# A change to a kernel

A Trainium2 kernel in raw Bass. Each change is traced through the code before it is run; then its result is given, and at the end why.

## The inputs

From the reference program:

~~~python
kernel_name = 'mk_decoder_preln_d1_seqx_r4_1d4873'
~~~

The reference program's inputs, by name, type and shape:

~~~text
x: float32 [8, 256, 256]
ctx_1024: float32 [8, 256, 256]
L0_attn_W_K: float32 [256, 256]
L0_attn_W_V: float32 [256, 256]
L0_attn_W1: float32 [64, 256]
L0_attn_W2: float32 [256, 64]
L0_attn_m1: float32 [64, 256]
L0_attn_m2: float32 [256, 64]
L0_xattn_Wq: float32 [256, 256]
L0_xattn_bq: float32 [256]
L0_xattn_Wk: float32 [256, 256]
L0_xattn_bk: float32 [256]
L0_xattn_Wv: float32 [256, 256]
L0_xattn_bv: float32 [256]
L0_ffn_Wqkv: float32 [6, 256, 3072]
L0_ffn_q_scale: float32 [6, 64]
L0_ffn_k_scale: float32 [6, 64]
L0_ffn_Wo: float32 [6, 1024, 256]
L0_ffn_ln_g: float32 [6, 256]
L0_ffn_ln_b: float32 [6, 256]
L0_ffn_W1: float32 [6, 256, 1364]
L0_ffn_b1: float32 [6, 1364]
L0_ffn_W2: float32 [6, 682, 256]
L0_ffn_b2: float32 [6, 256]
~~~

## The kernel

This version passes the check below. Parts that the changes do not touch are left out, as marked.

~~~python
import concourse.bass as bass
from concourse import mybir
from contextlib import ExitStack
FP32 = mybir.dt.float32
FP32R = mybir.dt.float32r
ALU = mybir.AluOpType
ACT = mybir.ActivationFunctionType
AXIS_X = mybir.AxisListType.X
P = 128
BATCH, TOKENS, DIM = 8, 256, 256
TILES = TOKENS // P
HALVES = DIM // P
MEMORY = 64
DEPTH, HEADS, HEAD_DIM, WINDOW = 6, 16, 64, 64
INNER = HEADS * HEAD_DIM
FFN = int(DIM * 4 * 2 / 3)
FFN_TILES = (FFN + P - 1) // P
FFN_REST = FFN - (FFN_TILES - 1) * P
# ... lines 19 to 23 left out
PAIRS = HEADS // 2
GROUPS = 2
GROUP_HEADS = HEADS // GROUPS
GROUP = GROUP_HEADS * HEAD_DIM
QUAD_HEADS = 4
FULL = FFN - FFN_REST
GATE_REST = 64
REST_AGAIN = GATE_REST - FFN_REST
REST_ROWS = GATE_REST + FFN_REST + FFN_REST - REST_AGAIN
REST_PLACES = ((0, 0, FFN_REST), (1, FFN_REST, GATE_REST), (0, GATE_REST, GATE_REST + FFN_REST), (1, GATE_REST + FFN_REST, REST_ROWS))
# ... lines 34 to 40 stand in the diff
WEIGHT_LOADS = (32, 64, 80, 112, 112, 128)
LAYER_COLS = (HALVES * 3 * GROUP, HALVES * 3 * GROUP, PAIRS * DIM, HALVES * FFN, HALVES * FFN, FFN_TILES * DIM)
COLS_UPTO = [sum(LAYER_COLS[:blk]) for blk in range(len(LAYER_COLS) + 1)]
SLOT_CHUNKS, CHUNK_PIECES = 2, 2
LAYER_CHUNKS = SLOT_CHUNKS * (BATCH - 2)
# ... lines 46 to 101 stand in the diff
def is_filled(n, item):
    kind = item[0]
    if kind in ("unit", "turn"):
# ... lines 105 to 111 stand in the diff
    at, slots = RING_FILLS.index((item, half)), 0
    j = at
    while slots > -3:
        j -= 1
        if j < 0:
            j, slots = j + len(RING_FILLS), slots - 1
        if RING_BANK[j] == RING_BANK[at] and (not isinstance(n, int) or is_filled(n + slots, RING_FILLS[j][0])):
            return n + slots, RING_FILLS[j]
    return None
def wait(eng, semaphore, value):
    if not isinstance(value, int) or value > 0:
        eng.wait_ge(semaphore, value)
def wait_apart(eng, semaphore, value, passed):
    eng.wait_ge(semaphore, value)
    eng.sem_inc(passed, 1)
class Slot:
    def __init__(self, n, layer=0, attend=True, ffn=True, late=True, early=True,
                 late_layer=None, early_layer=None, switch=None, next_batch=None, ffn_batch=None, chunk=None):
        self.n, self.layer, self.attend, self.ffn, self.late, self.early = n, layer, attend, ffn, late, early
# ... lines 131 to 134 left out
        self.last = isinstance(layer, int) and layer == DEPTH - 1
        self.next_batch, self.ffn_batch = next_batch, ffn_batch
    def first_head(self, k):
        return HEADS * self.n + QUAD_HEADS * k
    def does(self, item):
        kind = item[0]
# ... lines 141 to 147 stand in the diff
            return self.late if item[1] else self.early
        if kind == "input":
            return self.early
        return self.ffn
def run_slots(eng, slot):
    slot(Slot(-1, attend=False, ffn=False, late=False, next_batch=0))
# ... lines 154 to 163 left out
    last = DEPTH - 1
    slot(Slot(STEPS - 1, last, early=False, ffn_batch=BATCH - 2))
    slot(Slot(STEPS, last, attend=False, late=False, early=False, ffn_batch=BATCH - 1))
class Weights:
    STAGING = (SLOT_CHUNKS + 1) * CHUNK
    def __init__(self, nc, ctx, D):
        def two(name, shape):
            return [ctx.enter_context(nc.sbuf_tensor(f"{name}{part}", shape, FP32R)) for part in range(2)]
# ... lines 172 to 175 left out
        self.down = two("w_down", [P, FFN_TILES - 1, DIM])
        self.rest = ctx.enter_context(nc.sbuf_tensor("w_rest", [P, DIM], FP32R))
        self.rest_moved = ctx.enter_context(nc.semaphore("w_rest_moved"))
        self.staging = ctx.enter_context(nc.sbuf_tensor("staging", [P, self.STAGING], FP32))
        self.loaded, self.high, self.low = (ctx.enter_context(nc.semaphore(name)) for name in ("w_loaded", "w_high", "w_low"))
        self.raw_loaded, self.chunk_high, self.chunk_low = (ctx.enter_context(nc.semaphore(name))
                                                            for name in ("raw_loaded", "chunk_high", "chunk_low"))
        self.chunk_stored = ctx.enter_context(nc.semaphore("chunk_stored"))
        self.fetched = [ctx.enter_context(nc.semaphore(f"w_fetched{blk}")) for blk in range(len(LAYER_COLS))]
    def staged(self, blk):
# ... lines 186 to 191 left out
        at = 0 if blk == 3 else HALVES * 3 * GROUP - HALVES * FFN
        return self.staging[:, at:at + HALVES * FFN].rearrange("p (k n) -> p k n", k=HALVES)
    def split_views(self, blk):
# ... lines 195 to 199 left out
        if blk < 5:
            pieces = []
            at, rest = (FULL, 2 * FULL + GATE_REST) if blk == 3 else (0, 2 * FULL)
# ... lines 203 to 208 left out
        last, rest = FFN_TILES - 2, s[0:REST_ROWS, FFN_TILES - 1]
        return pieces + [[(s[:, last], self.down[0][:, last], self.down[1][:, last]),
                          (rest, self.rest[0:REST_ROWS], rest.bitcast(FP32R))]]
    def move_rest(self, sp):
        sp.wait_ge(self.low, LAYER_PIECES)
        low = self.staged(len(LAYER_COLS) - 1)[:, FFN_TILES - 1]
# ... lines 215 to 217 left out
    def stage(self, sp, blk):
# ... lines 219 to 227 left out
        elif blk < 5:
            cols = slice(FFN, 2 * FFN) if blk == 3 else slice(0, FFN)
# ... lines 230 to 232 left out
    def split_high(self, act, blk, piece):
# ... lines 234 to 237 left out
    def split_low(self, eng, blk, piece):
        eng.wait_ge(self.high, PIECES_UPTO[blk] + piece + 1)
        for raw, high, low in self.split_views(blk)[piece]:
# ... lines 241 to 266 left out
    def fetch(self, sp, blk, layer):
        sp.wait_ge(self.chunk_stored, layer * (LAYER_CHUNKS * 32) + LAYER_CHUNKS * 32 + 1)
        for part in range(2):
            cols = self.D["w_parts"][layer, part].rearrange("p c n -> p (c n)")[:, COLS_UPTO[blk]:COLS_UPTO[blk + 1]]
# ... lines 271 to 290 left out
        self.D, self.half = D, half
        self.x = [gates[:, TILES * j:TILES * j + TILES, :] for j in range(self.COUNT - 1)] + [res[:]]
        self.st = []
        at = HALVES * 3 * GROUP
# ... lines 295 to 303 left out
        self.passed = ctx.enter_context(nc.semaphore("last_passed"))
# ... lines 305 to 337 left out
def front(nc, T, D, W, N):
    with ExitStack() as ctx:
        def sb(name, shape, dt=FP32):
            return ctx.enter_context(nc.sbuf_tensor(name, shape, dt))
        def sem(name):
            return ctx.enter_context(nc.semaphore(name))
# ... lines 344 to 358 left out
        qT = [sb(f"fqT{j}", [P, HALVES, TOKENS]) for j in range(QUAD)]
# ... lines 360 to 362 left out
        pr = xnT
# ... lines 364 to 372 left out
        bank = [[ctx.enter_context(nc.psum_tensor(f"fb{j}{i}", [P, 2, DIM], FP32)) for i in range(2)]
                for j in range(QUAD - 1)]
# ... lines 375 to 382 left out
        turned, turned_out = sem("f_turned"), sem("f_turned_out")
# ... lines 384 to 387 left out
        score_ready, top, shift = sem("f_score_ready"), sem("f_top"), sem("f_shift")
        probs, inverse = sem("f_probs"), sem("f_inverse")
        probs_turned, probs_out = sem("f_probs_turned"), sem("f_probs_out")
        cross_ready, cross_added = sem("f_cross_ready"), sem("f_cross_added")
        x2_stored, y_stored = sem("f_x2_stored"), sem("f_y_stored")
        passed = sem("f_passed")
# ... lines 394 to 584 left out
                    pool.tensor_tensor(rstd[j][:], mv[j][:, :, 1], T["half"][:, 0:TILES], ALU.pow).then_inc(root, 1)
# ... lines 586 to 591 left out
        def _(dve):
# ... lines 593 to 629 left out
            for i in range(QUADS):
# ... lines 631 to 653 left out
                def add_cross(j):
                    k = i * QUAD + j
                    dve.wait_ge(cross_ready, k + 1)
                    dve.wait_ge(inverse, k + 1)
# ... lines 658 to 674 left out
def layers(nc, T, D, W, N):
    with ExitStack() as ctx:
        def sb(name, shape, dt=FP32):
            return ctx.enter_context(nc.sbuf_tensor(name, shape, dt))
        def sem(name):
            return ctx.enter_context(nc.semaphore(name))
        w_qkv, w_out, w_up, w_down = W.qkv, W.out, W.up, W.down
        params = sb("params", [P, 2 * FFN_TILES + 2 * HALVES])
        b_down = sb("b_down", [P, DIM])
        qk_scales = sb("qk_scales", [P, 2, 2, HEAD_DIM // 2])
        tables = sb("tables", [P, 4, TILES, HEAD_DIM])
        y_in = T["y_in"]
        xT = [sb(f"xT{s}", [P, HALVES, TOKENS + 2], FP32R) for s in range(2)]
        sums_sq = sb("sums_sq", [P, 4, GROUP_HEADS])
        query_scale = sb("query_scale", [P, TILES, HEADS])
        with_cos = sb("with_cos", [P, 4, GROUP])
        with_sin = sb("with_sin", [P, 4, GROUP])
        qT = sb("qT", [P, PAIRS, TOKENS])
# ... lines 693 to 702 stand in the diff
        ln_mv = sb("ln_mv", [P, TILES, 2])
        ln_rstd = sb("ln_rstd", [P, TILES])
        xn = sb("xn", [P, TILES, DIM])
        xnT = [sb(f"nT{s}", [P, HALVES, TOKENS], FP32R) for s in range(2)]
# ... lines 707 to 714 stand in the diff
        cleared, mid_loaded = sem("cleared"), [sem(f"mid_loaded{g}") for g in range(GROUPS)]
        y_loaded, res_loaded, y_stored = T["y_loaded"], sem("res_loaded"), sem("y_stored")
        input_filled, input_read, input_split = sem("input_filled"), sem("input_read"), sem("input_split")
        unit_filled, unit_read = ([sem(f"{name}{g}") for g in range(GROUPS)] for name in ("unit_filled", "unit_read"))
        turn_filled, turn_read = ([sem(f"{name}{g}") for g in range(GROUPS)] for name in ("turn_filled", "turn_read"))
        squares_summed, floored, parts_ready = sem("squares_summed"), sem("floored"), sem("parts_ready")
        query_added = sem("query_added")
        rotated, pool_step, tables_loaded, row_cleared = sem("rotated"), sem("pool_step"), sem("tables_loaded"), sem("row_cleared")
        scores_ready, scores_masked, exp_done = sem("scores_ready"), sem("scores_masked"), sem("exp_done")
        sums_inverted, probs_scaled = sem("sums_inverted"), [sem(f"probs_scaled{j}") for j in range(2)]
        probs_turned, probsT_copied, mixed = sem("probs_turned"), sem("probsT_copied"), sem("mixed")
        out_high, out_split = sem("out_high"), sem("out_split")
        attn_projected, acc_read, shifted = sem("attn_projected"), sem("acc_read"), sem("shifted")
        ln_stated, ln_moments, ln_root, ln_done = sem("ln_stated"), sem("ln_moments"), sem("ln_root"), sem("ln_done")
        ln_floor = sem("ln_floor")
        xn_turned, xn_read, gate_filled, gate_read = sem("xn_turned"), sem("xn_read"), sem("gate_filled"), sem("gate_read")
        value_filled, value_read, rest_read = sem("value_filled"), sem("value_read"), sem("rest_read")
        rest_high, rest_low, rest_moved = sem("rest_high"), sem("rest_low"), sem("rest_moved")
# ... lines 733 to 735 left out
        passed = sem("passed")
        block = ctx.enter_context(nc.Block())
        ident, mask, half, gates, res = T["ident"], T["mask"], T["half"], T["gates"], T["res"]
        def as_tiles(seq):
            return seq.rearrange("(t p) d -> p t d", p=P)
        def bank(item, half=0):
            return ring[bank_of(item, half)]
        def wide_bank(item):
            return bank(item)[:].rearrange("p (k n) -> p k n", k=2)
# ... lines 745 to 748 left out
        def values_made(m, g):
            return m * 6 + VALUES_DONE[g]
# ... lines 751 to 757 left out
        def _(sp):
            def load_tables(layer):
                wait(sp, parts_ready, layer * (BATCH * ROTATIONS))
# ... lines 761 to 765 left out
            def load_mid(m, g):
                sp.wait_ge(unit_read[g], values_made(m, g))
                cols = slice(g * GROUP, (g + 1) * GROUP)
# ... lines 769 to 777 left out
            def slot(s):
# ... lines 779 to 823 left out
                if s.ffn:
                    sp.wait_ge(rest_high, f + 1)
                    at = 0
# ... lines 827 to 840 left out
                if s.ffn:
                    wait(sp, acc_read, f * 2 + 2 + 1)
# ... lines 843 to 846 left out
            sp.sem_inc(y_stored, 1)
            sp.sem_inc(W.chunk_stored, 1)
            for blk in range(len(LAYER_COLS) - 1):
                sp.sem_inc(W.fetched[blk], 1)
# ... lines 851 to 853 left out
        def _(pe):
            PASSES = ((0, 0), (1, 0), (0, 1))
            def bank_free(s, item, half=0):
                before = fill_before(s.n, item, half)
                if before is None:
                    return
                n, (item, half) = before
                kind, f = item[0], n - 1
                if kind == "unit":
                    g, u = item[1:]
                    m = n if g else n + 1
                    if u < 4:
                        pe.wait_ge(parts_ready, rotation(m, g, u))
                    else:
                        pe.wait_ge(unit_read[g], unit_fill(m, g, u))
                elif kind == "turn":
                    g, u = item[1:]
                    pe.wait_ge(turn_read[g], turn_fill(n if g else n + 1, g, u))
                elif kind == "input":
                    pe.wait_ge(input_read, (n + 1) * HALVES + half + 1)
                    pe.wait_ge(input_split, (n + 1) * HALVES + half + 1)
# ... lines 875 to 880 stand in the diff
                    pe.wait_ge(rest_read, f + 1)
                elif kind == "gate":
                    pe.wait_ge(gate_read, f * 3 + item[1] + 1)
                else:
                    pe.wait_ge(value_read, f * 3 + item[1] + 1)
            def dense(s, item):
                n, kind = s.n, item[0]
                f = n - 1
                if kind == "input":
                    m = n + 1
                    pe.wait_ge(y_loaded, m * 16 + 16)
                    for h in range(HALVES):
                        bank_free(s, item, h)
                        for t in range(TILES):
                            last = pe.transpose(bank(item, h)[:, t * P:(t + 1) * P], y_in[:, t, h * P:(h + 1) * P], ident[:])
                        last.then_inc(input_filled, 1)
                elif kind == "unit":
# ... lines 898 to 913 left out
                elif kind == "turn":
# ... lines 915 to 921 left out
                    for p in range(4):
                        cols = slice(p * P, (p + 1) * P)
# ... lines 924 to 944 left out
                elif kind in ("gate", "value"):
# ... lines 946 to 952 left out
                    for k in range(1 if kind == "value" and i == 2 else 2):
                        col = (2 * i + k) * P + (FULL if kind == "gate" else 0)
                        for h in range(HALVES):
                            for a, w in PASSES:
                                last = pe.matmul(wide_bank(item)[:, k, :], w_up[w][:, h, col:col + P], xnT[a][:, h, :],
                                                 start=(h == 0 and (a, w) == PASSES[0]), stop=(h == HALVES - 1 and (a, w) == PASSES[-1]))
                    last.then_inc(gate_filled if kind == "gate" else value_filled, 1)
                elif kind == "down":
# ... lines 961 to 970 left out
                    if i == 2:
                        pe.wait_ge(rest_low, f + 1)
                        pe.wait_ge(rest_moved, f * 32 + 32)
                        for t in range(TILES):
                            last = pe.matmul(acc[:, t, :], rest_parts[0:REST_ROWS, t * P:(t + 1) * P], W.rest[0:REST_ROWS, :],
# ... lines 976 to 992 stand in the diff
            def turn_pair(s, item):
                k, j = item[1:]
# ... lines 995 to 1012 stand in the diff
                    pe.matmul(o[:, P:P + WINDOW], v_mid[:, cols], pT[:, P:P + WINDOW], start=True, stop=True)
                for o, cols, pT in heads:
                    pe.matmul(o[:, P + WINDOW:TOKENS], v[:, 1, cols], pT[:, P + WINDOW:TOKENS], start=True, stop=True).then_inc(mixed, 1)
            def slot(s):
                if isinstance(s.n, int) and s.n == -1:
                    pe.wait_ge(W.low, LAYER_PIECES)
                for item in PE_ORDER:
                    if not s.does(item):
# ... lines 1021 to 1031 stand in the diff
                        dense(s, item)
            pe.sem_inc(h_used, 1)
            run_slots(pe, slot)
        @block.scalar
        def _(act):
            def dense(s, item):
                n, kind = s.n, item[0]
                f = n - 1
                if kind == "input":
                    m = n + 1
                    for h in range(HALVES):
                        act.wait_ge(input_filled, m * HALVES + h + 1)
                        act.copy(xT[0][:, h, h:h + TOKENS], bank(item, h)[:, 0:TOKENS]).then_inc(input_read, 1)
                elif kind == "unit":
# ... lines 1046 to 1048 left out
                    if u < 4:
# ... lines 1050 to 1053 left out
                        act.activation(with_sin[:, u, :], bank(item)[:], ACT.Square, scale=1.0 if u % 2 else 1.0 / QK_SCALE).then_inc(unit_read[g], 1)
                    else:
                        wait(act, mixed, m * HEADS - HEADS + GROUP_HEADS * (g + 1) if not (isinstance(m, int) and m == 0) else 0)
                        act.copy(v[:, u - 4, g * GROUP:(g + 1) * GROUP], bank(item)[:]).then_inc(unit_read[g], 1)
                elif kind == "turn":
# ... lines 1059 to 1061 left out
                    wait(act, scores_ready, m * HEADS - HEADS + GROUP_HEADS * (g + 1) if not (isinstance(m, int) and m == 0) else 0)
                    dst = (kT if u % 2 else qT)[:, 4 * g:4 * g + 4, (u // 2) * P:(u // 2 + 1) * P]
                    act.copy(dst, bank(item)[:].rearrange("p (a b) -> p a b", a=4)).then_inc(turn_read[g], 1)
                elif kind == "norm_turn":
                    act.wait_ge(xn_turned, f + 1)
                    act.wait_ge(params_loaded, s.layer * 32 + 32)
                    at = 2 * FFN_TILES
                    for h in range(HALVES):
                        last = act.activation(xn[:, h, :], wide_bank(item)[:, h, :], ACT.Identity, bias=params[:, at + HALVES + h:at + HALVES + h + 1],
                                              scale=params[:, at + h:at + h + 1])
                    last.then_inc(xn_read, 1)
                    act.wait_ge(xn_read, f + 1)
                    act.copy(xnT[0][:], xn[:]).then_inc(xn_high, 1)
                elif kind == "gate":
                    i = item[1]
                    act.wait_ge(gate_filled, f * 3 + i + 1)
                    if i == 0 and isinstance(n, int) and n == 1:
                        act.wait_ge(N.y_stored, N.COUNT * 16)
                    if i == 0:
                        wait(act, h_low, f * 3 + 1)
                    for k in range(2):
                        j = 2 * i + k
                        rows = slice(0, P) if j < FFN_TILES - 1 else slice(GATE_REST, GATE_REST + FFN_REST)
                        last = act.activation(gates[rows, j, :], wide_bank(item)[rows, k, :], ACT.Gelu,
                                              bias=params[rows, FFN_TILES + j:FFN_TILES + j + 1])
                    last.then_inc(gate_read, 1)
                elif kind == "value":
                    i = item[1]
                    act.wait_ge(value_read, f * 3 + i + 1)
                    wait(act, h_used, f * 3 + i + 1)
                    tiles = min(2, FFN_TILES - 1 - 2 * i)
                    act.copy(hT[0][:, 0:tiles, :], gates[:, 2 * i:2 * i + tiles, :]).then_inc(h_high, 1)
                elif kind == "rest_high":
# ... lines 1095 to 1112 stand in the diff
                last.then_inc(probs_scaled[j], 1)
            def copy_turned(s, item):
# ... lines 1115 to 1128 stand in the diff
                for item in ACT_ORDER:
# ... lines 1130 to 1136 stand in the diff
                            copy_turned(s, item)
# ... lines 1138 to 1144 stand in the diff
        @block.gpsimd
        def _(pool):
            pool.memset(xn[0:1, 0, P:DIM], 0.0).then_inc(row_cleared, 1)
            for part in range(2):
                pool.memset(xT[part][:, 1, 0:1].bitcast(FP32), 0.0).then_inc(cleared, 1)
            def dense(s, item):
                n, kind = s.n, item[0]
                f = n - 1
                if kind == "rotate":
# ... lines 1154 to 1156 left out
                    wait_apart(pool, squares_summed, k, passed)
# ... lines 1158 to 1160 left out
                    if u % 2 == 0:
                        wait(pool, scores_masked, m * HEADS - HEADS + GROUP_HEADS * (g + 1) if not (isinstance(m, int) and m == 0) else 0)
                    if u % 2 == 0:
                        pool.tensor_tensor(query_scale[:, u // 2, g * GROUP_HEADS:(g + 1) * GROUP_HEADS], sums_sq[:, u, :],
                                           half[:, 0:GROUP_HEADS], ALU.pow).then_inc(rotated, 1)
# ... lines 1166 to 1173 left out
                elif kind == "norm_stats":
                    wait_apart(pool, ln_moments, f + 1, passed)
                    pool.tensor_scalar(ln_mv[:, :, 1], ln_mv[:, :, 1], EPS, None, ALU.add).then_inc(ln_floor, 1)
                    pool.wait_ge(ln_floor, f + 1)
                    pool.tensor_tensor(ln_rstd[:], ln_mv[:, :, 1], half[:, 0:TILES], ALU.pow).then_inc(ln_root, 1)
# ... lines 1179 to 1203 left out
        def _(dve):
            def build_tables(layer):
                dve.wait_ge(scales_loaded, layer * 16 + 16)
                dve.wait_ge(tables_loaded, layer * 16 + 16)
                for part in range(2):
                    scale = qk_scales[:, part].unsqueeze(1).broadcast_to([P, TILES, 2, HEAD_DIM // 2])
# ... lines 1210 to 1214 left out
            def dense(s, item):
# ... lines 1216 to 1223 left out
                elif kind == "rotate":
# ... lines 1225 to 1228 left out
                    made = bank(("unit", g, u))
                    dve.wait_ge(unit_read[g], unit_fill(m, g, u))
                    def heads(ap):
# ... lines 1232 to 1273 left out
                    dve.scalar_tensor_tensor(gates[0:FFN_REST, j, :], wide_bank(("gate", 2))[0:FFN_REST, 1, :], params[0:FFN_REST, j:j + 1],
                                             gates[GATE_REST:GATE_REST + FFN_REST, j, :], ALU.add, ALU.mult).then_inc(rest_read, 1)
# ... lines 1276 to 1284 left out
                elif kind == "low":
# ... lines 1286 to 1290 left out
                elif kind == "rest_low":
                    dve.wait_ge(rest_high, f + 1)
                    dve.tensor_tensor(rest_parts[GATE_REST:GATE_REST + FFN_REST, :], gates[0:FFN_REST, FFN_TILES - 1, :],
                                      rest_parts[0:FFN_REST, :].bitcast(FP32), ALU.subtract).then_inc(rest_low, 1)
                elif kind == "residual":
# ... lines 1296 to 1298 left out
            def mask_scores(s, k, j):
                H = s.first_head(k)
                if j == 0:
# ... lines 1302 to 1332 stand in the diff
                    N.take_stats(dve, N.COUNT - 1)
                    N.aggregate(dve, N.COUNT - 1)
                    for j in range(N.COUNT):
                        N.apply(dve, j)
                for item in DVE_ORDER:
                    if isinstance(s.n, int) and s.n == -1 and item == ("rotate", 0, 0):
                        build_tables(0)
                    if s.switch == "projections" and item == ("rotate", 0, 0):
                        build_tables(s.layer + 1)
                    if s.does(item):
                        kind = item[0]
                        if kind == "mask":
                            mask_scores(s, item[1], item[2])
# ... lines 1346 to 1356 stand in the diff
                        N.add_last(dve, acc)
            for semaphore in (acc_read, xn_low, h_low):
                dve.sem_inc(semaphore, 1)
            run_slots(dve, slot)
def decoder_kernel(nc, D):
    with ExitStack() as ctx:
        T = {
            "ident": ctx.enter_context(nc.sbuf_tensor("ident", [P, P], FP32)),
            "mask": ctx.enter_context(nc.sbuf_tensor("mask", [P, BAND], FP32)),
            "half": ctx.enter_context(nc.sbuf_tensor("half", [P, GROUP_HEADS], FP32)),
            "y_in": ctx.enter_context(nc.sbuf_tensor("y_in", [P, TILES, DIM], FP32)),
            "y_loaded": ctx.enter_context(nc.semaphore("y_loaded")),
        }
        T["acc"] = ctx.enter_context(nc.psum_tensor("acc", [P, TILES, DIM], FP32))
        T["gates"] = ctx.enter_context(nc.sbuf_tensor("gates", [P, FFN_TILES, TOKENS], FP32))
        T["res"] = ctx.enter_context(nc.sbuf_tensor("res", [P, TILES, DIM], FP32))
        W = Weights(nc, ctx, D)
        N = LastNorm(nc, ctx, D, T["gates"], T["res"], W, T["half"])
        front(nc, T, D, W, N)
        layers(nc, T, D, W, N)
def shape_constants():
# ... lines 1378 to 1383 left out
    mask = np.concatenate([band[0:P, 0:P], late], axis=1)
# ... lines 1385 to 1390 left out
    scale = (base[None, :] ** power[:, None]).astype(f32)
# ... lines 1392 to 1397 left out
def kernel(**inputs):
# ... lines 1399 to 1407 left out
    def down_rows(down):
        rest = down[:, FULL:]
        none = np.zeros((len(down), P - REST_ROWS, DIM), down.dtype)
        return np.concatenate([down, rest[:, :REST_AGAIN], rest, rest[:, REST_AGAIN:], none], axis=1)
    def next_weights(qkv, out, up, down):
# ... lines 1413 to 1416 left out
        down = down_rows(down).reshape(layers, FFN_TILES, P, DIM).transpose(0, 2, 1, 3).reshape(layers, P, LAYER_COLS[5])
# ... lines 1418 to 1439 left out
                                  columns(a["L0_ffn_ln_b"])], axis=2),
        "qk_scales": np.concatenate([a["L0_ffn_q_scale"], a["L0_ffn_k_scale"]], axis=1),
# ... lines 1442 to 1448 stand in the diff
    D["w_parts"] = nc.dram_tensor("w_parts_scratch", (DEPTH - 1, 2, P, LAYER_CHUNKS, CHUNK), FP32, kind="Internal").ap()
    for name in ("x2", "y"):
        D[name] = nc.dram_tensor(f"{name}_scratch", (BATCH, TOKENS, DIM), FP32, kind="Internal").ap()
# ... lines 1452 to 1454 left out
~~~

## The check

Each version is built for the chip and then run in the instruction-level simulator with its race detector on. The run must end, and the outputs must be finite and agree with the reference within bounds. A version can fail by a data race, a semaphore race, a deadlock, NaN or inf, wrong values, a read of memory that it has not written, or a refusal by the build. The simulator fills memory that was never written with NaN and refuses most reads of bytes that still belong to an earlier tile. The race detector takes semaphore waits and drains, with what follows from them, as order. Queue order serves between TensorE's matmuls and transposes, except in the row-tile case below; on another engine it does not order a compute instruction's write after an earlier compute instruction's read, whatever the distance. It also counts as data races, when nothing orders them, two engines on one PSUM bank and 32-partition quadrant, reads included; two matmuls from different row tiles of one tiling mode into one bank and quadrant; and two Pool instructions in which different Q7 cores both read or both write the same 16 partitions, the cores being counted from each operand's start partition. A wait on an engine's compute instruction covers its earlier compute instructions. Most reads of SBUF or PSUM bytes last written under another tensor's name are refused, padding included.

## Change 1, to the kernel above

~~~diff
--- before.py
+++ after.py
@@ -34,7 +34,7 @@
 W1_COLS = 2 * FULL + P
 BAND = TILES * P
 ROTATIONS = 8
-RING = 4
+RING = 7
 WEIGHT_PIECES = (6, 6, 4, 3, 3, 3)
 LAYER_PIECES = sum(WEIGHT_PIECES)
 PIECES_UPTO = [sum(WEIGHT_PIECES[:blk]) for blk in range(len(WEIGHT_PIECES) + 1)]
@@ -46,56 +46,50 @@
 CHUNK = COLS_UPTO[-1] // LAYER_CHUNKS
 PIECE = CHUNK // CHUNK_PIECES
 PE_ORDER = [
-    ("scores", 0), ("mix", 3), ("unit", 1, 0), ("unit", 1, 1), ("project_out", 0), ("unit", 1, 2), ("unit", 1, 3),
-    ("project_out", 1), ("turn", 1, 0), ("turned", 0, 0), ("turned", 0, 1),
-    ("scores", 1), ("mix", 0), ("turn", 1, 1), ("unit", 1, 4), ("unit", 1, 5), ("turn", 1, 3), ("turned", 1, 0), ("turn", 1, 2),
-    ("input",), ("turned", 1, 1), ("norm_turn",),
-    ("scores", 2), ("mix", 1), ("unit", 0, 0), ("gate", 0), ("gate", 1), ("unit", 0, 1), ("gate", 2), ("value", 0),
-    ("unit", 0, 2), ("turned", 2, 0), ("unit", 0, 3), ("turned", 2, 1),
-    ("scores", 3), ("mix", 2), ("value", 1), ("down", 0), ("unit", 0, 4), ("unit", 0, 5), ("value", 2), ("down", 1),
-    ("turn", 0, 2), ("turn", 0, 1), ("turned", 3, 0), ("turn", 0, 0), ("turn", 0, 3), ("down", 2), ("turned", 3, 1),
+    ("scores", 0),
+    ("scores", 1), ("mix", 2), ("mix", 3), ("unit", 1, 0), ("unit", 1, 1), ("unit", 1, 2), ("unit", 1, 3), ("project_out", 0),
+    ("project_out", 1), ("turned", 0, 0), ("turned", 0, 1), ("turn", 1, 0), ("turned", 1, 0), ("turn", 1, 1), ("turned", 1, 1),
+    ("unit", 1, 4), ("unit", 1, 5), ("turn", 1, 2), ("turn", 1, 3), ("input",),
+    ("scores", 2),
+    ("scores", 3), ("mix", 0), ("mix", 1), ("norm_turn",), ("unit", 0, 0), ("gate", 0), ("gate", 1), ("unit", 0, 1),
+    ("gate", 2), ("value", 0), ("unit", 0, 2), ("turned", 2, 0), ("unit", 0, 3), ("turned", 2, 1), ("value", 1), ("down", 0),
+    ("turned", 3, 0), ("unit", 0, 4), ("turned", 3, 1), ("value", 2), ("down", 1), ("unit", 0, 5), ("turn", 0, 2),
+    ("turn", 0, 1), ("turn", 0, 0), ("turn", 0, 3), ("down", 2),
 ]
 ACT_ORDER = [
-    ("out", 3), ("unit", 1, 0), ("exp", 0, 0), ("unit", 1, 1), ("exp", 0, 1), ("unit", 1, 2), ("unit", 1, 3), ("scale", 0, 1),
-    ("split_high", 0, 0), ("copied", 0, 0), ("split_high", 0, 1), ("copied", 0, 1), ("turn", 1, 0), ("exp", 1, 0),
-    ("exp", 1, 1), ("turn", 1, 1), ("unit", 1, 4), ("unit", 1, 5), ("turn", 1, 3), ("copied", 1, 0), ("turn", 1, 2), ("out", 0),
-    ("input",), ("copied", 1, 1), ("norm_turn",), ("exp", 2, 0), ("unit", 0, 0), ("exp", 2, 1), ("gate", 0), ("unit", 0, 1),
-    ("gate", 1), ("out", 1), ("gate", 2), ("split_high", 1, 0), ("unit", 0, 2), ("copied", 2, 0), ("value", 0), ("rest_high",),
-    ("split_high", 1, 1), ("copied", 2, 1), ("unit", 0, 3), ("exp", 3, 0), ("out", 2), ("value", 1), ("exp", 3, 1),
-    ("scale", 3, 0), ("unit", 0, 4), ("unit", 0, 5), ("value", 2), ("turn", 0, 2), ("turn", 0, 1), ("turn", 0, 0),
-    ("turn", 0, 3), ("copied", 3, 0), ("copied", 3, 1),
+    ("out", 2), ("out", 3), ("unit", 1, 0), ("exp", 0, 0), ("unit", 1, 1), ("exp", 0, 1), ("unit", 1, 2), ("exp", 1, 0),
+    ("unit", 1, 3), ("exp", 1, 1), ("scale", 0, 1), ("copied", 0, 0), ("copied", 0, 1), ("turn", 1, 0), ("copied", 1, 0),
+    ("turn", 1, 1), ("split_high", 0, 0), ("split_high", 0, 1), ("copied", 1, 1), ("unit", 1, 4), ("unit", 1, 5),
+    ("turn", 1, 2), ("turn", 1, 3), ("input",), ("out", 0), ("out", 1), ("norm_turn",), ("unit", 0, 0), ("exp", 2, 0),
+    ("exp", 2, 1), ("exp", 3, 0), ("exp", 3, 1), ("scale", 3, 0), ("gate", 0), ("unit", 0, 1), ("gate", 1), ("gate", 2),
+    ("value", 0), ("unit", 0, 2), ("rest_high",), ("copied", 2, 0), ("unit", 0, 3), ("copied", 2, 1), ("split_high", 1, 0),
+    ("split_high", 1, 1), ("value", 1), ("copied", 3, 0), ("unit", 0, 4), ("copied", 3, 1), ("value", 2), ("unit", 0, 5),
+    ("turn", 0, 2), ("turn", 0, 1), ("turn", 0, 0), ("turn", 0, 3), ("exp_table",),
 ]
 DVE_ORDER = [
-    ("mask", 0, 0), ("mask", 0, 1), ("out", 3), ("rotate", 1, 0), ("rotate", 1, 1), ("scale", 0, 0), ("inverse", 0, 1),
-    ("rotate", 1, 2), ("add_out",), ("rotate", 1, 3), ("mask", 1, 0), ("mask", 1, 1), ("norm_stats",), ("scale", 1, 0),
-    ("scale", 1, 1), ("norm_apply",), ("split_low", 0, 0), ("split_low", 0, 1), ("out", 0), ("input",), ("mask", 2, 0),
-    ("norm_turn",), ("mask", 2, 1), ("scale", 2, 0), ("rotate", 0, 0), ("scale", 2, 1), ("rotate", 0, 1), ("rest",),
-    ("value", 0), ("out", 1), ("rotate", 0, 2), ("low", 0), ("mask", 3, 0), ("rotate", 0, 3), ("value", 1), ("mask", 3, 1),
-    ("inverse", 3, 0), ("low", 1), ("value", 2), ("out", 2), ("rest_low",), ("split_low", 1, 0), ("low", 2), ("scale", 3, 1),
-    ("residual",), ("split_low", 1, 1),
+    ("mask", 0, 0), ("mask", 0, 1), ("mask", 1, 0), ("mask", 1, 1), ("out", 2), ("out", 3), ("rotate", 1, 0), ("rotate", 1, 1),
+    ("scale", 0, 0), ("inverse", 0, 1), ("rotate", 1, 2), ("scale", 1, 0), ("rotate", 1, 3), ("scale", 1, 1), ("add_out",),
+    ("norm_stats",), ("norm_apply",), ("split_low", 0, 0), ("split_low", 0, 1), ("input",), ("mask", 2, 0), ("mask", 2, 1),
+    ("mask", 3, 0), ("mask", 3, 1), ("out", 0), ("out", 1), ("norm_turn",), ("rotate", 0, 0), ("scale", 2, 0), ("scale", 2, 1),
+    ("inverse", 3, 0), ("scale", 3, 1), ("rotate", 0, 1), ("rest",), ("value", 0), ("rotate", 0, 2), ("low", 0), ("rest_low",),
+    ("rotate", 0, 3), ("value", 1), ("low", 1), ("value", 2), ("split_low", 1, 0), ("split_low", 1, 1), ("low", 2),
+    ("residual",),
 ]
 POOL_ORDER = [
-    ("rotate", 1, 0), ("rotate", 1, 1), ("rotate", 1, 2), ("rotate", 1, 3), ("norm_stats",), ("rotate", 0, 0), ("rotate", 0, 1),
-    ("rotate", 0, 2), ("norm_turn",), ("rotate", 0, 3),
+    ("rotate", 1, 0), ("rotate", 1, 1), ("rotate", 1, 2), ("rotate", 1, 3), ("norm_stats",), ("norm_turn",), ("rotate", 0, 0),
+    ("rotate", 0, 1), ("rotate", 0, 2), ("rotate", 0, 3),
 ]
 SHIFT_WIDE = 112
-ODD_FILL = ("turned", 3, 1)
 UNIT_AT, TRANSPOSE_AT = [{}, {}], [{}, {}]
-RING_FILLS, RING_BANK = [], []
-_next = 0
+RING_FILLS = []
 for _item in PE_ORDER:
     if _item[0] in ("unit", "turn"):
         _at = (UNIT_AT if _item[0] == "unit" else TRANSPOSE_AT)[_item[1]]
         _at[_item[2]] = len(_at) + 1
-    if _item[0] in ("unit", "turn", "turned", "input", "norm_turn", "gate", "value"):
-        for _half in range(HALVES if _item[0] == "input" else 1):
-            RING_FILLS.append((_item, _half))
-            if _item == ODD_FILL:
-                RING_BANK.append((_next + RING // 2) % RING)
-            else:
-                RING_BANK.append(_next)
-                _next = (_next + 1) % RING
-assert _next == 0
+    if _item[0] in ("unit", "turn", "turned", "input", "norm_turn", "gate", "value", "scores", "mix"):
+        RING_FILLS += [(_item, _half) for _half in range(2 if _item[0] in ("input", "scores") else 1)]
+assert len(RING_FILLS) % RING == 0
+RING_BANK = [_at % RING for _at in range(len(RING_FILLS))]
 VALUES_DONE = [max(UNIT_AT[g][4], UNIT_AT[g][5]) for g in range(GROUPS)]
 def bank_of(item, half=0):
     return RING_BANK[RING_FILLS.index((item, half))]
@@ -105,7 +99,7 @@
         return 0 <= n < STEPS if item[1] else -1 <= n < STEPS - 1
     if kind == "input":
         return -1 <= n < STEPS - 1
-    if kind == "turned":
+    if kind in ("turned", "scores") or kind == "mix" and item[1] < 2:
         return 0 <= n < STEPS
     return 1 <= n <= STEPS
 def fill_before(n, item, half=0):
@@ -141,7 +135,7 @@
         if kind in ("scores", "mask", "exp", "inverse", "scale", "turned", "copied"):
             return self.attend
         if kind in ("mix", "out"):
-            return self.attend if item[1] < 3 else not (isinstance(self.n, int) and self.n <= 0)
+            return self.attend if item[1] < 2 else not (isinstance(self.n, int) and self.n <= 0)
         if kind in ("split_high", "split_low"):
             return self.chunk is not None
         if kind in ("unit", "rotate", "turn"):
@@ -693,10 +687,10 @@
         kT = sb("kT", [P, PAIRS, TOKENS])
         v = sb("v", [P, TILES, INNER])
         v_mid = sb("v_mid", [P, INNER])
-        shift = sb("shift", [P, QUAD_HEADS, TILES])
-        sums = sb("sums", [P, 4, TILES])
-        probs = sb("probs", [P, 4, BAND])
-        probsT = sb("probsT", [P, QUAD_HEADS, BAND])
+        shift = sb("shift", [P, GROUP_HEADS, TILES])
+        sums = sb("sums", [P, GROUP_HEADS, TILES])
+        probs = sb("probs", [P, GROUP_HEADS, BAND])
+        probsT = sb("probsT", [P, GROUP_HEADS, BAND])
         oT = [sb(f"oT{s}", [P, PAIRS, TOKENS], FP32R) for s in range(2)]
         ln_stats = sb("ln_stats", [P, TILES, HALVES, 6])
         N.st.append(ln_stats[:, :, 0, :])
@@ -707,8 +701,6 @@
         hT = [sb(f"hT{s}", [P, 2, TOKENS], FP32R) for s in range(2)]
         rest_parts = sb("rest_parts", [P, TOKENS], FP32R)
         ring = [ctx.enter_context(nc.psum_tensor(f"ring{i}", [P, GROUP], FP32)) for i in range(RING)]
-        score = [ctx.enter_context(nc.psum_tensor(f"score{i}", [P, GROUP], FP32)) for i in range(2)]
-        mix = ctx.enter_context(nc.psum_tensor("mix", [P, 2, TOKENS], FP32))
         acc = T["acc"]
         w_fetched = W.fetched
         params_loaded, scales_loaded, tables_built = sem("params_loaded"), sem("scales_loaded"), sem("tables_built")
@@ -875,6 +867,11 @@
                 elif kind == "turned":
                     k, j = item[1:]
                     pe.wait_ge(probsT_copied, n * HEADS + QUAD_HEADS * k + 2 * j + 2)
+                elif kind == "scores":
+                    pe.wait_ge(scores_masked, n * HEADS + QUAD_HEADS * item[1] + QUAD_HEADS)
+                elif kind == "mix":
+                    k = item[1] if item[1] < 2 else item[1] - 4
+                    pe.wait_ge(out_split, n * PAIRS + 2 * k + 2)
                 elif kind == "norm_turn":
                     pe.wait_ge(xn_read, f + 1)
                 elif kind == "gate" and item[1] == 2:
@@ -976,17 +973,18 @@
                                              start=False, stop=True, skip_group_check=True)
                     last.then_inc(h_used, 1)
             sides = [slice(HEAD_DIM * side, HEAD_DIM * side + HEAD_DIM) for side in range(2)]
-            def quad_scores(s, t, H):
+            def quad_scores(s, item):
+                t = QUAD_HEADS * item[1]
                 if t % GROUP_HEADS == 0:
                     pe.wait_ge(turn_read[t // GROUP_HEADS], s.n * 4 + 4)
-                wait(pe, scores_masked, H)
-                pe.sem_inc(passed, 1)
+                for half in range(2):
+                    bank_free(s, item, half)
                 for k in range(QUAD_HEADS // 2):
                     pair = t // 2 + k
                     for w, first in enumerate((0, 0, WINDOW, P)):
                         for side, rows in enumerate(sides):
                             at = k * BAND + (w // 2) * P
-                            last = pe.matmul(score[side][sides[w % 2], at:at + P], qT[rows, pair, w * WINDOW:(w + 1) * WINDOW],
+                            last = pe.matmul(bank(item, side)[sides[w % 2], at:at + P], qT[rows, pair, w * WINDOW:(w + 1) * WINDOW],
                                              kT[rows, pair, first:first + P], start=True, stop=True)
                             if w == 3:
                                 last.then_inc(scores_ready, 1)
@@ -995,18 +993,21 @@
                 pe.wait_ge(probs_scaled[j], s.n * 4 + k + 1)
                 bank_free(s, item)
                 for side in range(2):
-                    pr = probs[:, 2 * j + side, :]
+                    pr = probs[:, QUAD_HEADS * (k % 2) + 2 * j + side, :]
                     for i in range(TILES):
                         last = pe.transpose(bank(item)[:, (TILES * side + i) * P:(TILES * side + i + 1) * P], pr[:, i * P:(i + 1) * P], ident[:])
                     last.then_inc(probs_turned, 1)
-            def quad_mix(n, t, H, Q):
+            def quad_mix(s, item):
+                n, k = s.n, item[1] if item[1] < 2 else item[1] - 4
+                t = (QUAD_HEADS * k) % HEADS
                 if t % GROUP_HEADS == 0:
-                    pe.wait_ge(unit_read[t // GROUP_HEADS], values_made(n, t // GROUP_HEADS))
-                    pe.wait_ge(mid_loaded[t // GROUP_HEADS], n * 32 + 32)
-                pe.wait_ge(probsT_copied, H + QUAD_HEADS)
-                wait(pe, out_split, Q)
-                heads = [(mix[sides[k % 2], k // 2, :], slice((t + k) * HEAD_DIM, (t + k + 1) * HEAD_DIM), probsT[:, k, :])
-                         for k in range(QUAD_HEADS)]
+                    m = n if k >= 0 else n - 1
+                    pe.wait_ge(unit_read[t // GROUP_HEADS], values_made(m, t // GROUP_HEADS))
+                    pe.wait_ge(mid_loaded[t // GROUP_HEADS], m * 32 + 32)
+                    pe.wait_ge(probsT_copied, s.first_head(k) + GROUP_HEADS)
+                bank_free(s, item)
+                heads = [(wide_bank(item)[sides[h % 2], h // 2, :], slice((t + h) * HEAD_DIM, (t + h + 1) * HEAD_DIM),
+                          probsT[:, t % GROUP_HEADS + h, :]) for h in range(QUAD_HEADS)]
                 for o, cols, pT in heads:
                     pe.matmul(o[:, 0:P], v[:, 0, cols], pT[:, 0:P], start=True, stop=True)
                 for o, cols, pT in heads:
@@ -1021,11 +1022,9 @@
                         continue
                     kind = item[0]
                     if kind == "scores":
-                        k = item[1]
-                        quad_scores(s, QUAD_HEADS * k, s.first_head(k))
+                        quad_scores(s, item)
                     elif kind == "mix":
-                        k = item[1] if item[1] < 3 else -1
-                        quad_mix(s.n, (QUAD_HEADS * k) % HEADS, s.first_head(k), s.n * PAIRS + 2 * k)
+                        quad_mix(s, item)
                     elif kind == "turned":
                         turn_pair(s, item)
                     else:
@@ -1095,18 +1094,19 @@
                     act.wait_ge(rest_read, f + 1)
                     wait(act, h_used, f * 3 + 1)
                     act.copy(rest_parts[0:FFN_REST, :], gates[0:FFN_REST, FFN_TILES - 1, :]).then_inc(rest_high, 1)
-            def exp(H, j):
-                for k in (2 * j, 2 * j + 1):
-                    act.wait_ge(scores_masked, H + k + 1)
+            def exp(s, k, j):
+                H, at = s.first_head(k), QUAD_HEADS * (k % 2)
+                for h in (2 * j, 2 * j + 1):
+                    act.wait_ge(scores_masked, H + h + 1)
                     for i in range(TILES):
                         cols = slice(i * P, (i + 1) * P)
-                        last = act.activation(probs[:, k, cols], probs[:, k, cols], ACT.Exp,
-                                              bias=shift[:, k, i:i + 1], scale=-1.0, accum_out=sums[:, k, i:i + 1])
+                        last = act.activation(probs[:, at + h, cols], probs[:, at + h, cols], ACT.Exp,
+                                              bias=shift[:, at + h, i:i + 1], scale=-1.0, accum_out=sums[:, at + h, i:i + 1])
                     last.then_inc(exp_done, 1)
             def scale_probs(s, k, j):
-                H = s.first_head(k)
+                H, at = s.first_head(k), QUAD_HEADS * (k % 2)
                 act.wait_ge(sums_inverted, H + 2 * j + 2)
-                for h in (2 * j, 2 * j + 1):
+                for h in (at + 2 * j, at + 2 * j + 1):
                     for i in range(TILES):
                         cols = slice(i * P, (i + 1) * P)
                         last = act.activation(probs[:, h, cols], probs[:, h, cols], ACT.Copy, scale=sums[:, h, i:i + 1])
@@ -1115,14 +1115,16 @@
                 k, j = item[1:]
                 H = s.first_head(k)
                 act.wait_ge(probs_turned, H + 2 * j + 2)
-                wait(act, mixed, H)
-                act.copy(probsT[:, 2 * j:2 * j + 2, :].rearrange("p a b -> p (a b)"), bank(("turned", k, j))[:]).then_inc(probsT_copied, 2)
-            def copy_out(s, k):
+                wait(act, mixed, s.first_head(k - k % 2))
+                at = QUAD_HEADS * (k % 2) + 2 * j
+                act.copy(probsT[:, at:at + 2, :].rearrange("p a b -> p (a b)"), bank(("turned", k, j))[:]).then_inc(probsT_copied, 2)
+            def copy_out(s, item):
+                k = item[1] if item[1] < 2 else item[1] - 4
                 pair = (2 * k) % PAIRS
                 act.wait_ge(mixed, s.first_head(k) + QUAD_HEADS)
                 if pair == 0:
                     wait(act, attn_projected, s.n)
-                act.copy(oT[0][:, pair:pair + 2, :], mix[:]).then_inc(out_high, 2)
+                act.copy(oT[0][:, pair:pair + 2, :], wide_bank(("mix", item[1]))).then_inc(out_high, 2)
             def slot(s):
                 if isinstance(s.n, int) and s.n == -1:
                     act.wait_ge(cleared, 2)
@@ -1130,7 +1132,7 @@
                     if s.does(item):
                         kind = item[0]
                         if kind == "exp":
-                            exp(s.first_head(item[1]), item[2])
+                            exp(s, item[1], item[2])
                         elif kind == "split_high":
                             W.chunk_split_high(act, s.layer, s.chunk, item[1], item[2])
                         elif kind == "copied":
@@ -1138,7 +1140,7 @@
                         elif kind == "scale":
                             scale_probs(s, item[1], item[2])
                         elif kind == "out":
-                            copy_out(s, item[1] if item[1] < 3 else -1)
+                            copy_out(s, item)
                         else:
                             dense(s, item)
             run_slots(act, slot)
@@ -1302,31 +1304,33 @@
                     if k % 2 == 0:
                         dve.wait_ge(rotated, s.n * ROTATIONS + 4 * (k // 2) + 4)
                     dve.wait_ge(scores_ready, H + QUAD_HEADS)
-                    wait(dve, probs_turned, H)
-                for h in (2 * j, 2 * j + 1):
+                    wait(dve, probs_turned, H - QUAD_HEADS)
+                for side in range(2):
                     dve.sem_inc(passed, 1)
-                    head, at = QUAD_HEADS * k + h, (h // 2) * BAND
+                    made, h = bank(("scores", k), side), QUAD_HEADS * (k % 2) + 2 * j + side
+                    head, at = QUAD_HEADS * k + 2 * j + side, j * BAND
                     for i, (a, b) in enumerate(((0, P), (P, BAND))):
-                        last = dve.tensor_tensor_reduce(out=probs[:, h, a:b], in0=score[h % 2][:, at + a:at + b], in1=mask[:, a:b],
+                        last = dve.tensor_tensor_reduce(out=probs[:, h, a:b], in0=made[:, at + a:at + b], in1=mask[:, a:b],
                                                         scale=query_scale[:, i, head:head + 1], scalar=3e38,
                                                         op0=ALU.add, op1=ALU.min, accum_out=shift[:, h, i:i + 1])
                     last.then_inc(scores_masked, 1)
-            def invert_sums(H, j):
-                pair = slice(2 * j, 2 * j + 2)
-                dve.wait_ge(exp_done, H + 2 * j + 2)
-                dve.reciprocal(sums[:, pair, :], sums[:, pair, :]).then_inc(sums_inverted, 2)
+            def invert_sums(s, k, j):
+                at = QUAD_HEADS * (k % 2) + 2 * j
+                dve.wait_ge(exp_done, s.first_head(k) + 2 * j + 2)
+                dve.reciprocal(sums[:, at:at + 2, :], sums[:, at:at + 2, :]).then_inc(sums_inverted, 2)
             def scale_probs(s, k, j):
-                H = s.first_head(k)
-                invert_sums(H, j)
-                dve.wait_ge(sums_inverted, H + 2 * j + 2)
-                for h in (2 * j, 2 * j + 1):
+                at = QUAD_HEADS * (k % 2) + 2 * j
+                invert_sums(s, k, j)
+                dve.wait_ge(sums_inverted, s.first_head(k) + 2 * j + 2)
+                for h in (at, at + 1):
                     for i, (a, b) in enumerate(((0, P), (P, BAND))):
                         last = dve.tensor_scalar(probs[:, h, a:b], probs[:, h, a:b], sums[:, h, i:i + 1], None, ALU.mult)
                 last.then_inc(probs_scaled[j], 1)
-            def split_out(s, k):
+            def split_out(s, item):
+                k = item[1] if item[1] < 2 else item[1] - 4
                 pair = (2 * k) % PAIRS
                 dve.wait_ge(out_high, s.n * PAIRS + 2 * k + 2)
-                dve.tensor_tensor(oT[1][:, pair:pair + 2, :], mix[:], oT[0][:, pair:pair + 2, :].bitcast(FP32),
+                dve.tensor_tensor(oT[1][:, pair:pair + 2, :], wide_bank(("mix", item[1])), oT[0][:, pair:pair + 2, :].bitcast(FP32),
                                   ALU.subtract).then_inc(out_split, 2)
             def slot(s):
                 if isinstance(s.n, int) and s.n == 0:
@@ -1346,11 +1350,11 @@
                         elif kind == "scale":
                             scale_probs(s, item[1], item[2])
                         elif kind == "inverse":
-                            invert_sums(s.first_head(item[1]), item[2])
+                            invert_sums(s, item[1], item[2])
                         elif kind == "split_low":
                             W.chunk_split_low(dve, s.layer, s.chunk, item[1], item[2])
                         elif kind == "out":
-                            split_out(s, item[1] if item[1] < 3 else -1)
+                            split_out(s, item)
                         else:
                             dense(s, item)
                     if isinstance(s.n, int) and s.n == -1 and item == ("input",):
@@ -1442,7 +1446,7 @@
     }
     arrays.update(shape_constants())
     arrays = {k: np.ascontiguousarray(v) for k, v in arrays.items()}
-    nc = bacc.Bacc("TRN2", target_bir_lowering=False, num_devices=1)
+    nc = bacc.Bacc("TRN2", target_bir_lowering=False, num_devices=1, dynamic_dma_scratch_size=1024)
     D = {name: nc.dram_tensor(f"in_{name}", v.shape, mybir.dt.from_np(v.dtype), kind="ExternalInput").ap()
          for name, v in arrays.items()}
     D["out"] = nc.dram_tensor("out", (BATCH, TOKENS, DIM), FP32, kind="ExternalOutput").ap()
~~~

### Trace

1. Hunks in order.
   - `RING` goes from 4 to 7 and `CHUNK` is untouched.
   - The five engine orders are rewritten, `ODD_FILL` goes, and `RING_FILLS` gains "scores" (two halves) and "mix". `RING_BANK` becomes index modulo 7.
   - `is_filled` and `does` now treat mix 0 and 1 as this slot's, and mix 2 and 3 as the next slot's.
   - `shift`, `sums`, `probs` and `probsT` double to 8 heads.
   - The `score` and `mix` PSUM tensors go.
   - `bank_free` gains scores and mix cases.
   - `quad_scores`, `turn_pair`, `quad_mix`, `exp`, `scale_probs`, `copy_turned`, `copy_out`, `mask_scores`, `invert_sums` and `split_out` are re-indexed by `k % 2`.
   - The DMA scratch is set to 1024.

2. Does the ring count satisfy the assert? Scores give 8, mix 4, unit 12, turn 8, turned 8, input 2, norm_turn 1, gate 3 and value 3. The sum is 49 = 7*7, so it holds. PSUM is 7 ring banks plus `acc` (2*256*4 = 2048 B), which is 8 banks, as before (4+2+1+1).

3. SBUF growth: `probs` +4096, `probsT` +4096, `shift` +32 and `sums` +32 come to 8256 B per partition. The scratch setting drops to 1024, against the 16 KiB SWDGE carveout that the Trainium skill's SBUF page gives. That is 15360 B less. The full total cannot be formed from the printed lines, but the net change is downward.

4. Bank reuse over one middle slot. Indices: scores 0 at 0,1; scores 1 at 2,3; mix 2 at 4; mix 3 at 5; unit 1,0 at 6; unit 1,1 at 7 (bank 0).
   - Unit 1,1 follows scores 0 half 0 and waits `scores_masked` at 16n+4, which mask 0,1 reaches.
   - Turned 0,1 is index 11, bank 4, after mix 2. It waits `out_split` at 8n+2*(-2)+2 = 8n-2, which the DVE's out 2 reaches. That DVE read itself waits `out_high`, so the ACT read is covered too.
   - Mix 0 is index 26, bank 5, after turn 1,3, and mix 1 is index 27, bank 6, after input half 0. Both predecessors have wait cases.
   - At n = 0, mix 2 is not filled, and `fill_before` steps back past it to turn 0,1 of slot -1. These closings hold.

5. Are the `probsT` halves overwritten too early? `copy_turned` waits `mixed` at `first_head(k - k % 2)`: 16n for quads 0,1 and 16n+8 for quads 2,3. Mix 2 and 3 of slot n bring `mixed` to 16n, and mix 0 and 1 bring it to 16n+8. Mix 2 sits ahead of the turned 0 items, so the half-slots are free when refilled.

6. Are the `probs` halves overwritten too early? Mask k waits `probs_turned` at H-4, which means every quad through k-2 has been transposed. The previous user of half `k % 2` is exactly quad k-2. Closed by `wait(dve, probs_turned, H - QUAD_HEADS)`.

7. Is `("exp_table",)` in `ACT_ORDER` handled? `does` falls through to `self.ffn`, and `dense` is entered. No printed branch takes the name, so on the printed lines nothing is issued.

8. Who increments `probs_scaled[1]`, which PE waits on before turned k,1? In each slot ACT runs scale 0,1, and DVE runs scale 1,1, scale 2,1 and scale 3,1. PE waits `probs_scaled[j], s.n * 4 + k + 1`. For turned 0,1 the value is 4n+1, and it must mean ACT's increment.
   - Can DVE's scale 1,1 increment before ACT's scale 0,1? Its path in `DVE_ORDER` is scale 0,0; inverse 0,1; rotate 1,2; scale 1,0; rotate 1,3; scale 1,1. Its waits are `exp_done` at 16n+4+2+2 = 16n+8 and DVE's own `sums_inverted`.
   - `exp_done` at 16n+8 comes from ACT's exp 1,1. The new `ACT_ORDER` reads `("exp", 1, 0), ("unit", 1, 3), ("exp", 1, 1), ("scale", 0, 1)`. So exp 1,1 stands before scale 0,1, and that wait does not cover scale 0,1.
   - In the old order scale 0,1 came before `("exp", 1, 0)`. The `exp_done` wait of DVE's scale 1,1 therefore also covered ACT's scale 0,1. That edge has been lost.

9. Could another edge restore it? Rotate 1,3 waits `unit_read[1]` for unit 1,3, also ahead of scale 0,1 on ACT. Part of DVE's rotate is left out. The first PE item that consumes ACT's scale 0,1 is turned 0,1 itself, and ACT's copied 0,0 follows scale 0,1 only afterwards. None of the printed lines before scale 1,1 leads back to it. The engines run apart except through semaphores, as the Trainium skill's architecture page says.

10. Concrete run at n = 0. `probs_scaled[1]` is 0. ACT finishes exp 1,1 and starts scale 0,1, which is four ACTIVATEs of 128 columns. DVE meanwhile passes `exp_done` >= 8, does one small reciprocal and four `tensor_scalar`s, then increments. Either may arrive first. PE's wait for >= 1 at turned 0,1 can be met by DVE's increment while ACT is still rewriting `probs[:, 2:4]`. The same holds in every attending slot. The transposes could then read unscaled heads.

11. The other counter, `probs_scaled[0]`: DVE does 0,0, 1,0 and 2,0, and ACT does 3,0. ACT's scale 3,0 waits `sums_inverted` from inverse 3,0, which follows DVE's scale 2,0. The next slot's DVE scale 0,0 waits an exp after ACT's scale 3,0. Ordered. On `probs_scaled[1]`, the step from DVE's 3,1 to the next slot's ACT 0,1 is ordered through inverse 0,1.

12. Deadlock: PE issues scores 0, scores 1 and mix 2; ACT's out 2 and DVE's masks then proceed. ACT's scale 0,1 needs only inverse 0,1, which DVE issues before rotate 1,2. No cycle was met in the new orders.

13. Weighing: space, banks and buffer halves close. The lost order between ACT's scale 0,1 and DVE's scale 1,1 leaves one semaphore value reachable by two unordered increments, with PE waiting on it. That is present from slot 0, whatever the timing. The unordered read of `probs` follows from the same fault, so the semaphore race is forecast as the first report.

Verdict before the run: it fails with a semaphore race (chance of passing: 6 in 100).

### Result

The version failed with a semaphore race.

~~~text
SemaphoreRace: DVE (I-18719) increments semaphore 198:probs_scaled1 from 1 to 2 and is not ordered after PE (I-2554)'s wait for it >= 1, which can be met by Activation (I-12702) (incremented it to 1) and also by this update: on hardware the wait may pass after either.
~~~

## Trying a fix

Step 8 found it: DVE's I-18719 is a `probs_scaled1` increment from scale 1,1, Activation's I-12702 is scale 0,1, and PE's I-2554 waits for 1 at turned 0,1. Putting `("scale", 0, 1)` back ahead of `("exp", 1, 1)` makes DVE's existing `exp_done` wait cover it, with no new semaphore.

~~~diff
--- before.py
+++ after.py
@@ -59,5 +59,5 @@
 ACT_ORDER = [
     ("out", 2), ("out", 3), ("unit", 1, 0), ("exp", 0, 0), ("unit", 1, 1), ("exp", 0, 1), ("unit", 1, 2), ("exp", 1, 0),
-    ("unit", 1, 3), ("exp", 1, 1), ("scale", 0, 1), ("copied", 0, 0), ("copied", 0, 1), ("turn", 1, 0), ("copied", 1, 0),
+    ("unit", 1, 3), ("scale", 0, 1), ("exp", 1, 1), ("copied", 0, 0), ("copied", 0, 1), ("turn", 1, 0), ("copied", 1, 0),
     ("turn", 1, 1), ("split_high", 0, 0), ("split_high", 0, 1), ("copied", 1, 1), ("unit", 1, 4), ("unit", 1, 5),
     ("turn", 1, 2), ("turn", 1, 3), ("input",), ("out", 0), ("out", 1), ("norm_turn",), ("unit", 0, 0), ("exp", 2, 0),
~~~

DVE's scale 1,1 waits for `exp_done` 16n+8, which now follows ACT's scale 0,1, so the second increment comes after the one PE counts. ACT's new earlier wait needs inverse 0,1, which needs only exp 0,1 and the rotations before it, so no cycle appears. Ring banks, counts and space stay the same. The risk left is another fault in the rewritten orders, in left-out lines, that the early report hid. Chance of passing: 76 in 100.

The patched version passed the check.

The pass confirms that the message is gone and that the kept ring, buffer halves and mask wait meet the check; the patched version was not run on a chip. It cures the fault, giving up exp 1,1 running ahead of scale 0,1 on ACT. The forecast's "needs only exp 0,1 and the rotations before it" is false: `DVE_ORDER` also puts the masks of quads 0 and 1, out 2, out 3 and scale 0,0 first. Placing scale 0,1 before exp 1,0 would order the counter too; that placing was not run.

## Why change 1 failed

Where every increment adds 1, as on `probs_scaled[1]`, an increment that a wait does not count must be ordered after that wait or after the increments that the wait counts. DVE's scale 1,1 was ordered after neither PE's wait at turned 0,1 nor ACT's scale 0,1, and the message names these three instructions. Before the change a second order, besides the old place of scale 0,1 in `ACT_ORDER`, protected the counter: the first mask of each quad waited with `wait(dve, probs_turned, H)`, so mask 1 at n = 0 started only after all of quad 0 was transposed, past PE's wait at turned 0,1. The change loosens it to `H - QUAD_HEADS`.

A chip could be harmed: engines meet only at semaphores, as the Trainium skill's architecture page says, so PE could transpose `probs[:, 2:4]` while ACT still scales it. The corruption itself was not run.

The trace in hindsight. Steps 8 and 10 decided it, and both hold. The account is incomplete, since step 6 quotes the loosened `probs_turned` wait only for buffer reuse, though the old value had also held DVE behind PE's wait. Step 1 is false in two details: the diff rewrites four engine orders, not five, and `quad_scores`, `copy_out` and `split_out` are moved to the ring banks without an index by `k % 2`. Part of step 9 rests on left-out lines. The patched version keeps the ring and buffer halves and swaps one pair in `ACT_ORDER`; its pass fits the closings in steps 2 to 6 and 12.

To carry over. When a reordering or a loosened wait lets two stages overlap, list every engine that increments each shared counter and check that the later stage's increment is still ordered after the earlier stage's wait or increment. A wait kept for buffer reuse may also have been what protected the counter.
